# A change to a kernel

A Trainium2 kernel in raw Bass. Each change is traced through the code before it is run; then its result is given, and at the end why.

## The inputs

From the reference program:

~~~python
kernel_name = 'mk_macaron_d2_jaxref_r8_ffe9b1'
~~~

The reference program's inputs, by name, type and shape:

~~~text
L0_attn_x: float32 [4, 1024, 128]
L0_attn_W_in: float32 [128, 1056]
L0_attn_A_log: float32 [32]
L0_attn_dt_bias: float32 [32]
L0_attn_B_norm_bias: float32 [1, 64]
L0_attn_C_norm_bias: float32 [1, 64]
L0_attn_W_out: float32 [256, 128]
L0_ffn_Wg: float32 [128, 8]
L0_ffn_bg: float32 [8]
L0_ffn_W1: float32 [8, 128, 512]
L0_ffn_b1: float32 [8, 512]
L0_ffn_W2: float32 [8, 512, 128]
L0_ffn_b2: float32 [8, 128]
L1_attn_Wq: float32 [128, 128]
L1_attn_bq: float32 [128]
L1_attn_Wk: float32 [128, 128]
L1_attn_bk: float32 [128]
L1_attn_Wv: float32 [128, 128]
L1_attn_bv: float32 [128]
L1_attn_Wo: float32 [128, 128]
L1_attn_bo: float32 [128]
L1_ffn_base_w: float32 [128, 128]
L1_ffn_base_b: float32 [128]
L1_ffn_gate_w: float32 [10, 128]
L1_ffn_lora_A: float32 [8, 16, 128]
L1_ffn_lora_B: float32 [8, 128, 16]
~~~

## The kernel

This version passes the check below. Parts that the changes do not touch are left out, as marked.

~~~python
from contextlib import ExitStack
import numpy as np
import concourse.bass as bass
from concourse import mybir
ALU = mybir.AluOpType
ACT = mybir.ActivationFunctionType
F32 = mybir.dt.float32
F16 = mybir.dt.float16
I32 = mybir.dt.int32
AX_X = mybir.AxisListType.X
P = 128
D = 128
BATCHES, TIME = 4, 1024
TILES = BATCHES * TIME // P
BATCH_TILES = TIME // P
GROUP = 4
GROUPS = TILES // GROUP
# ... lines 18 to 30 left out
class Core:
    def __init__(self, nc, ctx, x_in, consts):
# ... lines 33 to 36 left out
        self.mean = ctx.enter_context(nc.sbuf_tensor("ln_mean", [P, TILES], F32))
        self.rstd = ctx.enter_context(nc.sbuf_tensor("ln_rstd", [P, TILES], F32))
        self.tmp1 = ctx.enter_context(nc.sbuf_tensor("ln_tmp1", [P, TILES], F32))
        self.tmp2 = ctx.enter_context(nc.sbuf_tensor("ln_tmp2", [P, TILES], F32))
# ... lines 41 to 58 left out
    def sem(self, name):
        return self.ctx.enter_context(self.nc.semaphore(name))
# ... lines 61 to 80 left out
    def ln_stats(self, dve, chain, var_ready, rstd_ready, scale):
# ... lines 82 to 86 left out
        half, var = self.tmp1[:, ts], self.tmp2[:, ts]
        v.tensor_tensor(half, even, odd, ALU.subtract).then_inc(chain.sem, 1)
# ... lines 89 to 95 left out
        v.scalar_tensor_tensor(var, half, 0.25, var, ALU.mult, ALU.add).then_inc(var_ready, 1)
# ... lines 97 to 130 left out
class ExpertRows:
    def __init__(self, core):
        nc, E, H = core.nc, Experts.E, Experts.H
# ... lines 134 to 137 left out
        E, HC = Experts.E, Experts.HC
# ... lines 139 to 144 left out
class Experts:
    E, H, HC = 8, 512, 4
    Y_SCALE = 4096.0
    TOP = 16384.0
    def __init__(self, core, ctx, a, consts, shared, layer):
        nc = core.nc
        self.consts, self.layer = consts, layer
        def sb(name, shape, dt=F32):
            return ctx.enter_context(nc.sbuf_tensor(f"experts{self.layer}_{name}", shape, dt))
# ... lines 154 to 184 left out
        self.core, nc = core, core.nc
# ... lines 186 to 220 left out
class Preparation:
    def __init__(self, core, ctx, w):
        self.core, self.w = core, w
        nc = self.nc = core.nc
        def sb(name, shape, dt=F32):
            return ctx.enter_context(nc.sbuf_tensor(f"prep_{name}", shape, dt))
# ... lines 227 to 238 left out
        self.ps = ctx.enter_context(nc.psum_tensor("prep_ps", [P, 512], F32))
# ... lines 240 to 331 left out
def moe_ffn(core, tag, w, combine, after=None):
# ... lines 333 to 335 left out
    E, HC = w.E, w.HC
# ... lines 337 to 344 left out
    with ExitStack() as ctx:
        def sb(name, shape, dt=F32):
            return ctx.enter_context(nc.sbuf_tensor(f"{tag}_{name}", shape, dt))
# ... lines 348 to 352 left out
        with ExitStack() as rctx:
            def rsb(name, shape, dt=F32):
                return rctx.enter_context(nc.sbuf_tensor(f"{tag}_{name}", shape, dt))
            y = rsb("y", [P, YR, GROUP, D])
            yT = rsb("yT", [P, 2, GROUP * P])
# ... lines 358 to 364 left out
            both = rsb("both", [P, E, TILES])
# ... lines 366 to 397 left out
            def hot_free(eng, n):
                if n >= HOT:
                    eng.wait_ge(turned_in, n - HOT + 1)
            def high_is(engine, n):
                k, tile = n % 2, n // 2
# ... lines 403 to 409 stand in the diff
                        prep.pool_ones(pool)
                    g_.memset(go_on[:], 1.0).then_inc(pool_chain, 1)
                    pool.wait_ge(pool_chain, 1)
                    g_.memset(go_on[:, :, 0:1], 0.0).then_inc(front_ready, 1)
                    g_.memset(ends[:, :, 0:4], 0.0).then_inc(front_ready, 1)
                    pool.wait_ge(front_ready, 2)
                    for g in range(GROUPS):
                        tiles = slice(g * GROUP, (g + 1) * GROUP)
# ... lines 418 to 424 left out
                @block.sync
                def _(sp):
# ... lines 427 to 433 left out
                    for q in range(4):
                        part = slice(q * TILES // 4, (q + 1) * TILES // 4)
# ... lines 436 to 441 left out
                @block.vector
                def _(dve):
# ... lines 444 to 456 left out
                    def take_logits(g):
                        tiles = slice(g * GROUP, (g + 1) * GROUP)
# ... lines 459 to 535 left out
                @block.tensor
                def _(pe):
# ... lines 538 to 544 left out
                    def score(g):
# ... lines 546 to 548 left out
                        for j in range(GROUP):
                            ins = t.matmul(ps_l[:, g % 2, j * E:(j + 1) * E], yT[:, g % 2, j * P:(j + 1) * P], w.wg[:],
# ... lines 551 to 585 left out
                @block.scalar
                def _(act):
# ... lines 588 to 595 left out
                    for g in range(GROUPS):
# ... lines 597 to 601 left out
                        s.copy(yT[:, g % 2, :], ps_y[:, g % 2, :]).then_inc(yT_ready, 1)
# ... lines 603 to 608 left out
                    for m in range(len(by_act) + 1):
                        if m < len(by_act):
# ... lines 611 to 613 left out
                            s.activation(far[:, m % 2, :], w.iota[:], ACT.Square, bias=less_low[:, n % 2, n // 2:n // 2 + 1]
                                         ).then_inc(far_ready, 1)
                        if m:
# ... lines 617 to 619 left out
                            s.activation(hot_low[:, n % HOT, :], far[:, (m - 1) % 2, :], ACT.Relu, bias=1.0, scale=-1.0
                                         ).then_inc(low_hot_act, 1)
        SC = w.scales
        with ExitStack() as ectx:
            def esb(name, shape, dt=F32):
                return ectx.enter_context(nc.sbuf_tensor(f"{tag}_{name}", shape, dt))
# ... lines 626 to 632 left out
            ps_o = ectx.enter_context(nc.psum_tensor(f"{tag}_ps_o", [P, 2, 512], F32))
            ps_t = ectx.enter_context(nc.psum_tensor(f"{tag}_ps_t", [P, 2, 1024], F16))
            gathered = w.gathered
            stored = [sem(f"stored{i}") for i in range(RING)]
            ident_ready = sem("ident_ready")
            def load_owners(eng):
                words = [eng.value_load(owner[0:1, n:n + 1], min_val=0, max_val=8 ** 8 - 1) for n in range(WORDS)]
# ... lines 640 to 646 stand in the diff
                        if i >= RING:
                            pool.wait_ge(turned, i - RING + 1)
                        for j in range(BT):
                            n = i * BT + j
                            g_.indirect_dma_start(yg[:, i % RING, j].rearrange("p n d -> p (n d)"), None, w.y_rows.ap(),
                                                  bass.IndirectOffsetOnAxis(ap=index[:, n:n + 1], axis=0)
                                                  ).then_inc(gathered[i % RING], 16)
                @block.tensor
                def _(pe):
# ... lines 656 to 666 left out
                    def first_layer(i):
                        pe.wait_ge(ygT_ready, i + 1)
                        e = bass.ds(owners[i], 1)
                        for c in range(HC):
                            cols = slice(c * P, (c + 1) * P)
# ... lines 672 to 680 left out
                    def second_layer(i):
# ... lines 682 to 684 left out
                        for c in range(HC):
# ... lines 686 to 689 left out
                            for j in range(BT):
                                rows = slice(j * P, (j + 1) * P)
                                o = ps_o[:, i % 2, j * D:(j + 1) * D]
# ... lines 693 to 707 left out
                @block.scalar
                def _(act):
# ... lines 710 to 717 left out
                    def gelu(i):
                        e = owners[i]
                        for c in range(HC):
# ... lines 721 to 724 left out
                            s.activation(hT[:, i % 2, c, :], ps_h[:, i % 2, c, :], ACT.Gelu,
                                         bias=w.b1T[:, bass.ds(e * HC + c, 1)], scale=SC[:, 6:7]).then_inc(h_ready, 1)
# ... lines 727 to 734 left out
                @block.vector
                def _(dve):
                    owners = load_owners(dve)
                    def halves(i):
                        if i >= 2:
                            dve.wait_ge(out_done, i - 1)
                        for n in range(2):
                            part = slice(n * HC // 2, (n + 1) * HC // 2)
# ... lines 743 to 785 left out
class Uses:
    GAP = 0.1
    def __init__(self, banks, full, free, streams):
        self.banks, self.full, self.free, self.place, self.taken = banks, full, free, {}, 0
        self.streams = streams = {name: (start + 1e-4 * n, steps) for n, (name, (start, steps)) in enumerate(streams.items())}
        self.moves, self.move = {name: [] for name in streams}, {}
        read, at, moved = [0.0] * len(banks), {name: 0 for name in streams}, {name: 0.0 for name in streams}
# ... lines 793 to 813 left out
    def take(self, pe, key):
        assert self.place[key] == self.taken, key
        self.taken += 1
        n, b = divmod(self.place[key], len(self.banks))
        if n:
            pe.wait_ge(self.free[b], n)
        return self.banks[b]
    def written(self, ins, key):
        ins.then_inc(self.full[self.place[key] % len(self.banks)], 1)
    def wait(self, eng, key):
        n, b = divmod(self.place[key], len(self.banks))
        eng.wait_ge(self.full[b], n + 1)
        return self.banks[b]
    def read(self, ins, key):
        ins.then_inc(self.free[self.place[key] % len(self.banks)], 1)
    def wait_read(self, eng, key):
        n, b = divmod(self.place[key], len(self.banks))
        eng.wait_ge(self.free[b], n + 1)
# ... lines 832 to 864 left out
class SsmWeights:
    LOADS = 16 * 10
    def __init__(self, core, ctx, a, consts):
        nc, self.a, self.consts = core.nc, a, consts
        def sb(name, shape):
            return ctx.enter_context(nc.sbuf_tensor(f"states_{name}", shape, F32))
        self.H, self.N = a["L0_attn_A_log"].shape[0], a["L0_attn_B_norm_bias"].shape[-1]
# ... lines 872 to 880 left out
    def load(self, sp):
        a, consts, shape = self.a, self.consts, [P, self.N]
        for dst, src in ((self.win[:], a["L0_attn_W_in"]), (self.wout[:], a["L0_attn_W_out"].rearrange("(i p) d -> p i d", p=P)),
                         (self.sums[:], consts["sums"]), (self.shift[:], consts["shift"]), (self.masks[:], consts["masks"]),
                         (self.A_b[:], a["L0_attn_A_log"].unsqueeze(0).broadcast_to([P, self.H])),
                         (self.bias_b[:], a["L0_attn_dt_bias"].unsqueeze(0).broadcast_to([P, self.H])),
# ... lines 887 to 890 left out
def ssm(core, tag, weights, combine):
    core.next_stage()
    nc = core.nc
    NT, H, N, R, PD = BATCH_TILES, 32, 64, 2, 8
    DI = H * PD
# ... lines 896 to 901 left out
    v, s_, t_, g_ = nc.vector, nc.scalar, nc.tensor, nc.gpsimd
    with ExitStack() as ctx:
        def sb(name, shape, dt=F32):
            return ctx.enter_context(nc.sbuf_tensor(f"{tag}_{name}", shape, dt))
# ... lines 906 to 908 left out
        yT = sb("yT", [P, NT * P])
# ... lines 910 to 914 left out
        sm = {n: sb(n, [P, NT, H]) for n in ("u", "e", "dt", "lam", "g", "vn", "w", "ld", "ldf", "thm", "ang",
# ... lines 916 to 919 left out
        outp = sb("outp", [P, SLOTS, 8, H])
        xw = sb("xw", [P, SLOTS, K_X, H])
# ... lines 922 to 934 left out
        bank = ctx.enter_context(nc.psum_tensor(f"{tag}_ps", [P, 4, 512], F32))
        ring = ctx.enter_context(nc.psum_tensor(f"{tag}_ring", [P, 4, 512], F32))
        ps_o = [bank[:, i, :] for i in range(3)]
# ... lines 938 to 941 left out
        S = {n: sem(n) for n in names}
        def slots(g):
            return slice(g % 3 * GROUP, g % 3 * GROUP + GROUP)
# ... lines 945 to 955 left out
        streams = {}
        for g in range(GROUPS):
            streams["g", g] = G_AT[g], [(("g", g, "y"), NORM + 6, NORM + 8)] + [(("g", g, j), NORM + 10 + 1.5 * j, NORM + 12 + 1.5 * j) for j in range(GROUP)]
            streams["x", g] = X_AT[g], [(("x", g, k), step, step + 2) for k, step in widths(g)]
        for b in range(BATCHES):
            streams["c", b] = C_AT[b], [(("c", b, 0), 9, 13.5), (("c", b, 1), 10.5, 14.8), (("c", b, "ang"), 12, 16), (("c", b, "vn"), 13.2, 18.6),
                                        (("c", b, 2), 14, 18), (("c", b, 3), 15.5, 19.3)]
        for n in range(TILES):
            streams["t", n] = K[n], [(("t", n), -18, -16)]
            if n % NT < NT - 1:
                streams["st", n] = K[n], [(("st", n), -0.6, 2.6)]
            streams["u", n] = K[n], [(("u", n), 17.5, 19.5)]
            streams["r", n] = K[n], [(("r", n), 21, 23.5)]
        uses = Uses([ring[:, i, :] for i in range(4)], [sem(f"full{i}") for i in range(4)], [sem(f"free{i}") for i in range(4)], streams)
        def moving(name, stream):
            return 0, uses.moving(name, stream)
        def tile_columns(j):
            return slice(j * P, (j + 1) * P)
        def variances(g, engine, chain):
            ts = slice(g * GROUP, (g + 1) * GROUP)
            even, odd = core.stats[:, ts, 1], core.stats[:, ts, 4]
            half, var, mean = core.tmp1[:, ts], core.tmp2[:, ts], core.mean[:, ts]
            engine.tensor_tensor(half, even, odd, ALU.subtract).then_inc(chain.sem, 1)
# ... lines 979 to 981 left out
            chain.link(engine.tensor_tensor(half, half, half, ALU.mult))
            engine.tensor_scalar(mean, mean, -0.5, None, ALU.mult).then_inc(chain.sem, 1)
            engine.tensor_scalar(half, half, 0.25, None, ALU.mult).then_inc(chain.sem, 1)
            chain.n += 2
            chain.link(engine.tensor_scalar(var, var, 1.0 / D, LN_EPS, ALU.mult, ALU.add))
            engine.tensor_tensor(var, var, half, ALU.add).then_inc(chain.sem, 1)
            chain.n += 1
        def wait_inputs(eng, n):
            g, j = divmod(n, GROUP)
# ... lines 991 to 997 stand in the diff
                    yield NORM + 6
                    pe.wait_ge(S["y_ready"], g + 1)
                    ps = uses.take(pe, ("g", g, "y"))
                    for j in range(GROUP):
                        ins = t_.transpose(ps[:, tile_columns(j)], y[:, j, :], core.ident[:])
                    uses.written(ins, ("g", g, "y"))
                    for j in range(GROUP):
# ... lines 1005 to 1007 left out
                        ps = uses.take(pe, ("g", g, j))
                        uses.written(t_.matmul(ps[:, 0:RAW], yT[:, tile_columns(g % 2 * GROUP + j)], win[:, DI + XR:DP],
                                               start=True, stop=True), ("g", g, j))
                def widen(g):
                    for k, step in widths(g):
                        yield step
                        ps = uses.take(pe, ("x", g, k))
                        for i, j in enumerate([k] if k < 4 else [2 * (k - 4), 2 * (k - 4) + 1]):
                            w = win[:, 0:512] if k < 4 else win[:, 512:768]
                            ins = t_.matmul(ps if k < 4 else ps[:, i * 256:(i + 1) * 256], yT[:, tile_columns(g % 2 * GROUP + j)], w,
                                            start=True, stop=True)
                        uses.written(ins, ("x", g, k))
                def coefficients(b):
                    def decays(n):
                        ps = uses.take(pe, ("c", b, n))
                        for k in range(4):
                            ld = sm["ld" if n >= 2 or k else "ldf"]
                            ins = t_.matmul(ps[:, tile_columns(k)], sums[:, n // 2 * 4 + k, :],
                                            ld[:, n % 2 * GROUP:n % 2 * GROUP + GROUP].rearrange("p t h -> p (t h)"), start=True, stop=True)
                        uses.written(ins, ("c", b, n))
# ... lines 1028 to 1034 left out
                    ps = uses.take(pe, ("c", b, "ang"))
                    t_.matmul(ps[:, 0:256], sums[:, 5, :], flat(sm["thm"][:]), start=True, stop=False, skip_group_check=True)
                    uses.written(t_.matmul(ps[:, H:256], sums[:, 7, :], flat(sm["thx"][:, 0:NT - 1]), start=False, stop=True,
# ... lines 1038 to 1040 left out
                    ps = uses.take(pe, ("c", b, "vn"))
                    vn = flat(sm["vn"][:])
                    t_.matmul(ps[:, 0:256], shift[:, 0, :], vn, start=True, stop=False, skip_group_check=True)
                    uses.written(t_.matmul(ps[:, 0:(NT - 1) * H], shift[:, 1, :], vn[:, H:NT * H], start=False, stop=True,
# ... lines 1045 to 1049 left out
                def turn(n):
                    yield -18
                    pe.wait_ge(S["rot_ready"], n // GROUP + 1)
                    ps = uses.take(pe, ("t", n))
                    q = n % SLOTS
                    t_.transpose(ps[:, 0:P], rot[:, q, 0:2, :].rearrange("p r n -> p (r n)"), core.ident[:])
                    for r in range(R):
                        ins = t_.matmul(ps[r * N:(r + 1) * N, P:2 * P], rot[:, q, 2, :], core.ident[:], start=True, stop=True,
                                        skip_group_check=True)
                    uses.written(ins, ("t", n))
                def dots(n):
# ... lines 1061 to 1065 left out
                    for r in range(R):
# ... lines 1067 to 1069 left out
                        rows, o = slice(r * N, (r + 1) * N), ps_s[:, n % 2, r, :]
                        k, q = bct[rows, n % 2, 0, :], bct[rows, n % 2, 1, :]
                        for m in range(0, P, BLOCK):
                            t_.matmul(o[m:m + 32, 0:32], k[:, m:m + 32], q[:, m:m + 32], start=True, stop=True, skip_group_check=True)
                        for m in (0, 64):
                            t_.matmul(o[m:m + 32, 32:64], k[:, m:m + 32], q[:, m + 32:m + 64], start=True, stop=True, skip_group_check=True)
                        ins = t_.matmul(o[0:64, 64:128], k[:, 0:64], q[:, 64:128], start=True, stop=True, skip_group_check=True)
                        ins.then_inc(S["s_done"], 1)
                def next_state(n):
                    yield -0.6
                    pe.wait_ge(S["x2_ready"], n + 1)
                    ps = uses.take(pe, ("st", n))
                    for r in range(R):
                        ins = t_.matmul(ps[r * N:(r + 1) * N, 0:DI], rot[:, n % SLOTS, r, :], weighed(n, 6, r, slice(0, P)), start=True, stop=True,
                                        skip_group_check=True)
                    uses.written(ins, ("st", n))
                def weighed(n, k, r, rows):
                    return X[rows, n % 2, k, :].rearrange("p (h r d) -> p h r d", h=H, r=R)[:, :, r, :]
                def near_level(n, o, k, x, r, start, stop):
                    for m in range(0, P, BLOCK):
                        rows = slice(m, m + BLOCK)
                        ins = t_.matmul(o[rows], near[rows, n % 2, k, r, :], weighed(n, x, r, rows), start=start, stop=stop,
# ... lines 1092 to 1143 left out
            def _(act):
# ... lines 1145 to 1185 left out
                def coefficients(b):
# ... lines 1187 to 1196 left out
                    s_.activation(sm["u"][:], sm["e"][:], ACT.Ln, bias=1.0).then_inc(S["ln_done"], 1)
                    act.wait_ge(S["lam_exp"], b + 1)
                    s_.activation(sm["el"][:], sm["el"][:], ACT.Ln, bias=1.0).then_inc(S["el_done"], 1)
# ... lines 1200 to 1236 left out
                    s_.activation(sm["cos"][:], sm["cos"][:], ACT.Copy, bias=1.0, scale=-2.0).then_inc(S["sin_ready"], 1)
# ... lines 1238 to 1326 left out
            def _(dve):
# ... lines 1328 to 1331 left out
                def take(g):
                    for j in range(GROUP):
                        yield NORM - 7.5 + 2.46 * j if g < 2 else 5 * j + 11
                        combine.add(dve, g * GROUP + j)
# ... lines 1336 to 1491 left out
                def scale(n):
                    for i in range(3):
# ... lines 1494 to 1497 left out
                        v.tensor_tensor(Y6[:, 2 * i:2 * i + 2].rearrange("p k (h d) -> p (k h) d", h=H),
                                        ps_o[i].rearrange("p (q d) -> p q d", d=PD),
                                        outp[:, n % SLOTS, 2 * i:2 * i + 2, :].rearrange("p k h -> p (k h)").unsqueeze(2)
                                        .broadcast_to([P, 2 * H, PD]), ALU.mult).then_inc(S["scaled"], 1)
# ... lines 1502 to 1518 left out
                for i in range(3):
                    v.memset(ps_o[i], 0.0).then_inc(S["dve_chain"], 1)
# ... lines 1521 to 1530 left out
class Scores:
    CAPS = (2, 2)
    def __init__(self):
        H = TIME // 2
# ... lines 1535 to 1537 left out
        self.works, self.flushes, self.last_work, self.steps = [], {}, {}, GROUPS * 4
# ... lines 1539 to 1572 left out
    def of(self, s):
        return self.pieces[s // 4 % 2]
    def first_work(self, g):
        return min(n for n, (s, _) in enumerate(self.works) if s // 4 == g)
class LastWeights:
    LOADS = 16 * 15
    def __init__(self, core, ctx, a, consts):
        nc, self.a, self.consts = core.nc, a, consts
        def sb(name, shape):
            return ctx.enter_context(nc.sbuf_tensor(f"last_{name}", shape, F32))
# ... lines 1583 to 1586 left out
        self.wqkv = sb("wqkv", [P, 3 * D])
        self.wo = sb("wo", [P, D])
        self.base_b = sb("base_b", [P, D])
        self.bias = sb("bias", [P, 4 * D])
# ... lines 1591 to 1593 left out
        self.turns = [(self.rows[:, n, :], P, self.wqkv[:, n * D:(n + 1) * D] if n < 3 else self.wo[:]) for n in range(4)] + \
            [(self.rows[:, 4, :], P, self.wcat[:, 0:D]), (self.rows[:, 5, :], P, self.wcat[:, D:2 * D]),
             (self.rows[0:self.E, 6, :], self.E, self.wcat[:, 2 * D:2 * D + self.E]), (self.rows[:, 7, :], P, self.lB[:])]
    def load(self, sp):
        a, rows = self.a, self.rows
        for n, x in enumerate("qkvo"):
            sp.dma_start(rows[:, n, :], a[f"L1_attn_W{x}"]).then_inc(self.loaded, 16)
            sp.dma_start(self.bias[:, n * D:(n + 1) * D], a[f"L1_attn_b{x}"].unsqueeze(0).broadcast_to([P, D])).then_inc(self.loaded, 16)
# ... lines 1602 to 1607 left out
def layer1(core, tag, a, out, weights, combine):
# ... lines 1609 to 1614 left out
    H = TIME // 2
    ET, RANK, _ = a["L1_ffn_lora_A"].shape
    E = a["L1_ffn_gate_w"].shape[0]
    PSLOTS = 14
    v, s_, t_, g_ = nc.vector, nc.scalar, nc.tensor, nc.gpsimd
    cut = Scores()
    NW = len(cut.works)
    with ExitStack() as ctx:
        def sb(name, shape, dt=F32):
            return ctx.enter_context(nc.sbuf_tensor(f"{tag}_{name}", shape, dt))
# ... lines 1625 to 1627 left out
        wcat, lB, wqkv, wo, base_b, bias, order, tri = (weights.wcat, weights.lB, weights.wqkv, weights.wo, weights.base_b,
                                                        weights.bias, weights.order, weights.tri)
        T4 = GROUP * D
        y = [sb(f"y{i}", [P, GROUP, D]) for i in range(3)]
        yT = [sb(f"yT{i}", [P, T4]) for i in range(3)]
        z, zw, zwT = ([sb(f"{n}{i}", [P, GROUP, D]) for i in range(2)] for n in ("z", "zw", "zwT"))
        logits, left, eq, key, both = ([sb(f"{n}{i}", [P, GROUP, E]) for i in range(2)] for n in ("logits", "left", "eq", "key", "both"))
        te = [sb(f"te{i}", [P, GROUP, ET]) for i in range(2)]
        top, some = ([sb(f"{n}{i}", [P, GROUP]) for i in range(2)] for n in ("top", "some"))
        qk = sb("qk", [P, 2, GROUP, 2 * D])
# ... lines 1638 to 1644 left out
        oTs = sb("oTs", [P, H])
# ... lines 1646 to 1648 left out
        bank = ctx.enter_context(nc.psum_tensor(f"{tag}_ps", [P, 5, 512], F32))
        bank2 = ctx.enter_context(nc.psum_tensor(f"{tag}_ps2", [P, 3, 512], F32))
        ps_s = [bank[:, 0:2, :], bank[:, 2:4, :]]
        ps_o = bank[:, 4, :]
        names = ("dve_chain pool_chain act_chain const_ready zeroed counted0 counted1 counted2 rstd0 rstd1 rstd2 y0 y1 y2 left0 left1 "
                 "exp0 exp1 zw0 zw1 base0 base1 z0 z1 x1 x2 x3 qk_taken v_taken squared ss_ready norm_ready qn_ready hi_ready split_ready "
                 "s_done e_done m_done pv_done v_staged oT_read o_done projected stored logits0 logits1 rec_ready").split()
        S = {n: sem(n) for n in names}
        def group(g):
            return slice(g * GROUP, (g + 1) * GROUP)
        BEGIN = 70
        M = [BEGIN + cut.first_work(g) for g in range(GROUPS)] + [BEGIN + NW]
        L1_AT = [0, 15] + [M[g] - (76 if g % 2 else 94) for g in range(2, GROUPS)]
        P_AT = [L1_AT[g] + 29 for g in range(GROUPS)]
        LAST_GATHER = [BEGIN + cut.last_work[s, len(cut.of(s)) - 1] + 2.6 for s in range(cut.steps)]
        E_AT = [LAST_GATHER[4 * g + 3] + 6 for g in range(GROUPS)]
        L2_AT = [E_AT[g] + 9 for g in range(GROUPS)]
        W_AT = -12
        streams = {"w": (W_AT, [(("w", 0), 0, 2), (("w", 1), 0.5, 2.5)])}
        streams |= {("o", s): (LAST_GATHER[s], [(("o", s), 3, 5)]) for s in range(cut.steps)}
        for g in range(GROUPS):
# ... lines 1670 to 1680 stand in the diff
                    ps = uses.take(pe, key)
                    for j in range(GROUP):
                        ins = t_.transpose(ps[:, j * P:(j + 1) * P], src[:, j, :], core.ident[:])
                    uses.written(ins, key)
                def multiply(key, srcT, w, width):
                    ps = uses.take(pe, key)
                    for j in range(GROUP):
                        ins = t_.matmul(ps[:, j * width:(j + 1) * width], srcT[:, j * P:(j + 1) * P], w, start=True, stop=True)
                    uses.written(ins, key)
                def lora(i, g):
# ... lines 1691 to 1695 left out
                    multiply((i, g, "base"), yT[2 * i], wcat[:, 0:D], D)
                    yield 10.8
                    multiply((i, g, "z"), yT[2 * i], wcat[:, D:2 * D], D)
                    yield 11.6
                    multiply((i, g, "gate"), yT[2 * i], wcat[:, 2 * D:2 * D + E], E)
# ... lines 1701 to 1704 left out
                    uses.wait_read(pe, (i, g, "zw"))
                    multiply((i, g, "moe"), flat(zwT[i][:]), lB[:], D)
                def heads(g):
                    yield 6
                    pe.wait_ge(S["y1"], g + 1)
# ... lines 1710 to 1718 stand in the diff
                        ps = uses.take(pe, ("p", g, j)).bitcast(F16)
                        for n in range(2 * HG):
                            ins = t_.transpose(ps[:, n * P:(n + 1) * P],
                                               split[:, j, n // HG, n % HG * HG:n % HG * HG + HG].rearrange("p h x d -> p (h x d)"), ident16[:])
                        uses.written(ins, ("p", g, j))
                def scores():
                    for w, (s, visits) in enumerate(cut.works):
                        yield BEGIN + w - 1.1
                        g, hg, b = s // 4, s % 4, s // 8
                        if s % 4 == 0 and w == cut.first_work(g):
                            uses.wait_read(pe, ("p", g, GROUP - 1))
                            uses.wait_read(pe, ("p", g, GROUP - 2))
                        if w >= 2:
                            pe.wait_ge(S["e_done"], cut.exps_done[w - 2])
                        for part in range(2):
                            for i, (f, h) in enumerate(visits):
                                r = slice(h * 32, h * 32 + 32)
                                for kb, q0, width, at in cut.of(s)[f][part:part + 1]:
                                    ins = t_.matmul(ps_s[w % 2][:, i, at:at + width], qkT[r, b % 2, hg, 1, kb * P:(kb + 1) * P],
                                                    qkT[r, b % 2, hg, 0, q0:q0 + width], start=True, stop=True, skip_group_check=True)
                        ins.then_inc(S["s_done"], 1)
                def gathers():
                    for s in range(cut.steps):
                        NF = len(cut.of(s))
                        for f in range(NF):
                            w = cut.last_work[s, f]
                            yield max(BEGIN + w + 2.6, LAST_GATHER[s - 1] + 2.2 if s and f == 0 else 0)
                            pe.wait_ge(S["e_done"], cut.exps_done[w])
                            pe.wait_ge(S["m_done"], cut.masks_done[w])
# ... lines 1748 to 1754 stand in the diff
                                    ins = t_.matmul(ps_o[VP * h:VP * h + VP, q0 % H:q0 % H + width], vs[:, s % 2, kb, h, :],
                                                    probs[:, n % PSLOTS, i, at:at + width],
                                                    start=(f == 0), stop=(f == NF - 1), skip_group_check=True)
                            ins.then_inc(S["pv_done"], 1)
# ... lines 1759 to 1765 stand in the diff
                        uses.written(ins, ("o", s))
                def project(g):
                    yield 1
                    pe.wait_ge(S["o_done"], 4 * g + 4)
                    turn(("e", g, "o"), O[:, g % 2])
                    yield 5
                    uses.wait_read(pe, ("e", g, "o"))
                    multiply(("e", g, "out"), oT, wo[:], D)
                def turn_weights():
                    pe.wait_ge(weights.loaded, weights.LOADS)
                    for half in range(2):
                        yield 0.5 * half
                        ps = uses.take(pe, ("w", half))
                        for n, (src, k, _) in enumerate(weights.turns[4 * half:4 * half + 4]):
                            ins = t_.transpose(ps[:, n * P:n * P + k], src, core.ident[0:k, 0:k])
                        uses.written(ins, ("w", half))
# ... lines 1782 to 1789 left out
            @block.scalar
            def _(act):
                def lora(i, g):
# ... lines 1793 to 1796 left out
                    uses.read(s_.copy(yT[2 * i][:], ps), (i, g, "y"))
# ... lines 1798 to 1801 left out
                    uses.read(s_.copy(flat(z[i][:]), ps), (i, g, "z"))
# ... lines 1803 to 1806 left out
                    uses.read(s_.copy(flat(logits[i][:]), ps[:, 0:GROUP * E]), (i, g, "gate"))
# ... lines 1808 to 1810 left out
                def heads(g):
# ... lines 1812 to 1815 left out
                    uses.read(s_.copy(yT[1][:], ps), ("p", g, "y"))
# ... lines 1817 to 1820 left out
                    s_.activation(sq[:], qk[:, g % 2], ACT.Square).then_inc(S["squared"], 1)
# ... lines 1822 to 1828 left out
                    for j in range(GROUP):
# ... lines 1830 to 1832 left out
                        uses.read(s_.copy(qkT[:, b % 2, :, :, at:at + P].rearrange("p g n c -> p n g c"),
                                          ps.rearrange("p (n g c) -> p n g c", n=2, g=HG)), ("p", g, j))
                def exps():
                    for w, (s, visits) in enumerate(cut.works):
                        yield BEGIN + w
                        act.wait_ge(S["s_done"], w + 1)
                        if w >= PSLOTS:
                            before, read = cut.works[w - PSLOTS]
                            act.wait_ge(S["pv_done"], cut.flushes[before, read[-1][0]])
                        for i, n, width in cut.runs[w]:
                            s_.activation(probs[:, w % PSLOTS, i:i + n, 0:width], ps_s[w % 2][:, i:i + n, 0:width], ACT.Exp,
                                          scale=SCALE / (UNIT * UNIT)).then_inc(S["e_done"], 1)
                def project(g):
# ... lines 1846 to 1849 left out
                    uses.read(s_.copy(oT[:], ps), ("e", g, "o"))
                def turn_weights():
                    for half in range(2):
                        yield 1.8 + 0.5 * half, ("w", half)
                        ps = uses.wait(act, ("w", half))
                        for n, (_, k, dst) in enumerate(weights.turns[4 * half:4 * half + 4]):
                            ins = s_.copy(dst, ps[:, n * P:n * P + k])
                        uses.read(ins, ("w", half))
# ... lines 1858 to 1862 left out
            @block.gpsimd
            def _(pool):
                chain = Chain(pool, S["pool_chain"])
                def norm(i, g):
# ... lines 1867 to 1873 left out
                    half, var, mean = core.tmp1[:, ts], core.tmp2[:, ts], core.mean[:, ts]
                    g_.tensor_tensor(half, even, odd, ALU.subtract).then_inc(chain.sem, 1)
# ... lines 1876 to 1880 left out
                    g_.tensor_scalar(half, half, 0.25, None, ALU.mult).then_inc(chain.sem, 1)
# ... lines 1882 to 1885 left out
                def heads(g):
# ... lines 1887 to 1891 left out
                    for n in range(2):
                        qn = qk[:, g % 2].rearrange("p j (n h d) -> p j n h d", n=2, d=DK)[:, :, n]
# ... lines 1894 to 1896 left out
                def values():
                    for s in range(cut.steps):
                        g, hg, b = s // 4, s % 4, s // 8
                        yield M[0] - 3 if s == 0 else (LAST_GATHER[s - 2] + 0.8 if s >= 2 else M[0] - 2.5) if s % 4 else max(
                            LAST_GATHER[s - 2] + 0.8, uses.at(("p", g), 15.6))
                        if hg == 0:
                            pool.wait_ge(S["v_taken"], g + 1)
                        if s >= 2:
                            pool.wait_ge(S["pv_done"], cut.flushes[s - 2, len(cut.of(s - 2)) - 1])
# ... lines 1906 to 1913 left out
                interleave([(0, values())] + [(L1_AT[g] - 9, fetch(g)) for g in range(GROUPS)] + [(0, uses.moving(("p", g), heads(g))) for g in range(GROUPS)] +
                           [(at[g], norm(i, g)) for i, at in enumerate((L1_AT, P_AT, L2_AT)) for g in range(GROUPS)])
                core.clear(pool)
            @block.vector
            def _(dve):
# ... lines 1919 to 1925 left out
                def count(i, g):
                    for j in range(GROUP):
                        tile = slice(g * GROUP + j, g * GROUP + j + 1)
                        ins = v.bn_stats(flat(core.stats[:, tile, :]), flat(core.x[:, tile, :]))
                    ins.then_inc(S[f"counted{i}"], 1)
                def lora(i, g):
# ... lines 1932 to 1944 left out
                    uses.read(v.scalar_tensor_tensor(xg, ps.rearrange("p (j d) -> p j d", j=GROUP), 0.5, xg, ALU.mult, ALU.add), (i, g, "base"))
# ... lines 1946 to 1979 left out
                    uses.read(v.tensor_copy(flat(zwT[i][:]), ps), (i, g, "zw"))
# ... lines 1981 to 1983 left out
                    uses.read(v.tensor_tensor(xg, xg, ps.rearrange("p (j d) -> p j d", j=GROUP), ALU.add), (i, g, "moe"))
# ... lines 1985 to 1990 left out
                        combine.add(dve, g * GROUP + j)
                def heads(g):
                    b, half = g // 2, g % 2
                    yield 4
                    if g:
# ... lines 1996 to 2011 stand in the diff
                        dve.wait_ge(S["v_staged"], 8 * (b - 1))
                    ins = v.tensor_tensor(V[:, b % 2, half * GROUP:(half + 1) * GROUP].rearrange("p t g h d -> p t (g h) d")[:, :, :, 0:DK],
                                          ps.rearrange("p (t h d) -> p t h d", t=GROUP, d=DK),
                                          bias[:, 2 * D:3 * D].rearrange("p (h d) -> p h d", d=DK).unsqueeze(1)
                                          .broadcast_to([P, GROUP, NH, DK]), ALU.add)
                    uses.read(ins, ("p", g, "v"))
# ... lines 2018 to 2030 left out
                    qkh = qk[:, g % 2].rearrange("p j (h d) -> p (j h) d", d=DK)
                    v.scalar_tensor_tensor(qkh, qkh, UNIT, rt[:].unsqueeze(2).broadcast_to([P, GROUP * 2 * NH, DK]),
                                           ALU.mult, ALU.mult).then_inc(S["qn_ready"], 1)
                    for n in range(2):
                        qn = qk[:, g % 2].rearrange("p j (n h d) -> p j n h d", n=2, d=DK)[:, :, n]
# ... lines 2036 to 2041 left out
                def masks():
                    for w, (s, visits) in enumerate(cut.works):
                        yield BEGIN + w + 1.2
                        if cut.masks[w]:
                            dve.wait_ge(S["e_done"], cut.exps_done[w])
                        for i, n, at, _ in cut.masks[w]:
                            p = probs[:, w % PSLOTS, i:i + n, at:at + P]
                            v.tensor_tensor(p, p, tri[:].unsqueeze(1).broadcast_to([P, n, P]), ALU.mult).then_inc(S["m_done"], 1)
# ... lines 2050 to 2060 stand in the diff
                        dve.wait_ge(S["rec_ready"], s + 1)
                        if hg == 0 and g >= 2:
                            uses.wait(dve, ("e", g - 2, "o"))
                        ins = v.tensor_tensor(O[:, g % 2, :, hg * 32:(hg + 1) * 32].rearrange("p t (h d) -> p t h d", d=DK), o[:, :, :, 0:DK],
                                              rec[:].rearrange("p (t h) -> p t h", h=HG).unsqueeze(3)
                                              .broadcast_to([P, GROUP, HG, DK]), ALU.mult)
                        uses.read(ins, ("o", s))
# ... lines 2068 to 2070 left out
                def project(g):
# ... lines 2072 to 2074 left out
                    uses.read(v.scalar_tensor_tensor(xg, ps.rearrange("p (j d) -> p j d", j=GROUP), 0.5, xg, ALU.mult, ALU.add), ("e", g, "out"))
                    uses.wait_read(dve, ("e", g, "out"))
                    chain.link(v.tensor_tensor(xg, xg, bias[:, 3 * D:4 * D].unsqueeze(1).broadcast_to([P, GROUP, D]), ALU.add))
                    count(2, g)
                dve.wait_ge(weights.loaded, weights.LOADS)
                v.tensor_scalar(bias[:, 3 * D:4 * D], bias[:, 3 * D:4 * D], 0.5, None, ALU.mult).then_inc(chain.sem, 1)
# ... lines 2081 to 2089 left out
            @block.sync
# ... lines 2091 to 2098 left out
        core = Core(nc, ctx, a["L0_attn_x"], consts)
# ... lines 2100 to 2139 left out
~~~

## The check

Each version is built for the chip and then run in the instruction-level simulator with its race detector on. The run must end, and the outputs must be finite and agree with the reference within bounds. A version can fail by a data race, a semaphore race, a deadlock, NaN or inf, wrong values, a read of memory that it has not written, or a refusal by the build. The simulator fills memory that was never written with NaN and refuses most reads of bytes that still belong to an earlier tile.

## Change 1, to the kernel above

~~~diff
--- before.py
+++ after.py
@@ -403,7 +403,7 @@
                 return engine.tensor_scalar(hot_high[:, n % HOT, :], w.iota[:, 0:NB * BT], high_digit[:, k, tile:tile + 1],
                                             w.token[:, tile:tile + 1], ALU.is_equal, ALU.mult)
             index_ready = sem("index_ready")
-            with nc.Block() as block:
+            with nc.Block(no_gpsimd_drain=True) as block:
                 @block.gpsimd
                 def _(pool):
                     if prep:
@@ -640,7 +640,7 @@
                 return [(words[i // 8] >> 3 * (i % 8)) & 7 for i in range(NB)]
             turned, ygT_ready, h_done, h_ready = sem("turned"), sem("ygT_ready"), sem("h_done"), sem("h_ready")
             high_ready, low_ready, out_done, out_ready = sem("high16"), sem("low16"), sem("out_done"), sem("out_ready")
-            with nc.Block() as block:
+            with nc.Block(no_gpsimd_drain=True) as block:
                 @block.gpsimd
                 def _(pool):
                     for i in range(NB):
@@ -991,7 +991,7 @@
             uses.wait_read(eng, ("x", g, j))
             uses.wait_read(eng, ("x", g, 4 + j // 2))
             eng.wait_ge(S["w_ready"], g + 1)
-        with nc.Block() as block:
+        with nc.Block(no_gpsimd_drain=True) as block:
             @block.tensor
             def _(pe):
                 def project(g):
@@ -1670,11 +1670,11 @@
             for i, at in enumerate((L1_AT, L2_AT)):
                 streams[i, g] = at[g], [((i, g, "y"), 6, 8), ((i, g, "base"), 10, 12), ((i, g, "z"), 10.8, 12.8),
                                         ((i, g, "gate"), 11.6, 13.4), ((i, g, "zw"), 21, 23), ((i, g, "moe"), 25, 27)]
-            streams["p", g] = P_AT[g], [(("p", g, "y"), 6, 8), (("p", g, "q"), 10, 12), (("p", g, "k"), 10.8, 12.8), (("p", g, "v"), 11.6, 13.6)] + \
+            streams["p", g] = P_AT[g], [(("p", g, "y"), 6, 8), (("p", g, "qk0"), 10, 12), (("p", g, "qk1"), 10.8, 12.8), (("p", g, "v"), 11.6, 13.6)] + \
                 [(("p", g, j), 32 + 1.2 * j, 34 + 1.2 * j) for j in range(GROUP)]
             streams["e", g] = E_AT[g], [(("e", g, "o"), 1, 3), (("e", g, "out"), 5, 7)]
         uses = Uses([bank2[:, i, :] for i in range(3)], [sem(f"full{i}") for i in range(3)], [sem(f"free{i}") for i in range(3)], streams)
-        with nc.Block() as block:
+        with nc.Block(no_gpsimd_drain=True) as block:
             @block.tensor
             def _(pe):
                 def turn(key, src):
@@ -1710,9 +1710,15 @@
                     turn(("p", g, "y"), y[1])
                     yield 10
                     uses.wait_read(pe, ("p", g, "y"))
-                    for n in range(3):
-                        multiply(("p", g, "qkv"[n]), yT[1], wqkv[:, n * D:(n + 1) * D], D)
-                        yield (10.8, 11.6, 32)[n]
+                    for n in range(2):
+                        ps = uses.take(pe, ("p", g, ("qk0", "qk1")[n]))
+                        for j in range(2):
+                            ins = t_.matmul(ps[:, j * 2 * D:(j + 1) * 2 * D], yT[1][:, (2 * n + j) * P:(2 * n + j + 1) * P], wqkv[:, 0:2 * D],
+                                            start=True, stop=True)
+                        uses.written(ins, ("p", g, ("qk0", "qk1")[n]))
+                        yield (10.8, 11.6)[n]
+                    multiply(("p", g, "v"), yT[1], wqkv[:, 2 * D:3 * D], D)
+                    yield 32
                     pe.wait_ge(S["split_ready"], g + 1)
                     for j in range(GROUP):
                         yield 32 + 1.2 * j
@@ -1748,7 +1754,7 @@
                             if f == 0:
                                 pe.wait_ge(S["v_staged"], s + 1)
                                 if s:
-                                    pe.wait_ge(S["oT_read"], s)
+                                    pe.wait_ge(S["oT_read"], 2 * s)
                             for kb, q0, width, at in cut.of(s)[f]:
                                 for h in range(HG):
                                     n, i = cut.where[s, f, h]
@@ -1759,7 +1765,7 @@
                 def turn_sums():
                     for s in range(cut.steps):
                         yield uses.at(("o", s), 3)
-                        pe.wait_ge(S["oT_read"], s + 1)
+                        pe.wait_ge(S["oT_read"], 2 * s + 2)
                         ps = uses.take(pe, ("o", s))
                         for j in range(GROUP):
                             ins = t_.transpose(ps[:, j * P:(j + 1) * P], oTs[:, j * P:(j + 1) * P], core.ident[:])
@@ -1996,16 +2002,16 @@
                         uses.wait(dve, ("p", g - 1, "y"))
                     normalize(1, g)
                     for n in range(2):
-                        yield 11.8 + 0.8 * n, ("p", g, "qk"[n])
-                        ps = uses.wait(dve, ("p", g, "qk"[n]))
+                        yield 11.8 + 0.8 * n, ("p", g, ("qk0", "qk1")[n])
+                        ps = uses.wait(dve, ("p", g, ("qk0", "qk1")[n]))
                         if g >= 2 and n == 0:
                             dve.wait_ge(S["split_ready"], g - 1)
-                        ins = v.tensor_tensor(qk[:, g % 2, :, n * D:(n + 1) * D], ps.rearrange("p (j d) -> p j d", j=GROUP),
-                                              bias[:, n * D:(n + 1) * D].unsqueeze(1).broadcast_to([P, GROUP, D]), ALU.add)
-                        uses.read(ins, ("p", g, "qk"[n]))
+                        ins = v.tensor_tensor(qk[:, g % 2, 2 * n:2 * n + 2, :], ps.rearrange("p (j d) -> p j d", j=2),
+                                              bias[:, 0:2 * D].unsqueeze(1).broadcast_to([P, 2, 2 * D]), ALU.add)
+                        uses.read(ins, ("p", g, ("qk0", "qk1")[n]))
                     yield 13.4, ("p", g, "v")
-                    uses.wait_read(dve, ("p", g, "q"))
-                    uses.wait_read(dve, ("p", g, "k"))
+                    uses.wait_read(dve, ("p", g, "qk0"))
+                    uses.wait_read(dve, ("p", g, "qk1"))
                     dve.sem_inc(S["qk_taken"], 2)
                     ps = uses.wait(dve, ("p", g, "v"))
                     if b >= 2:
@@ -2050,11 +2056,13 @@
                 def close():
                     for s in range(cut.steps):
                         g, hg = s // 4, s % 4
-                        yield LAST_GATHER[s] + 1.4
-                        dve.wait_ge(S["pv_done"], cut.flushes[s, len(cut.of(s)) - 1])
-                        if s:
-                            uses.wait(dve, ("o", s - 1))
-                        v.tensor_copy(oTs[:], ps_o).then_inc(S["oT_read"], 1)
+                        for half in range(2):
+                            yield LAST_GATHER[s] + (0.2, 1.4)[half]
+                            dve.wait_ge(S["pv_done"], cut.flushes[s, len(cut.of(s)) - 2 + half])
+                            if s:
+                                uses.wait(dve, ("o", s - 1))
+                            queries = slice(half * H // 2, (half + 1) * H // 2)
+                            v.tensor_copy(oTs[:, queries], ps_o[:, queries]).then_inc(S["oT_read"], 1)
                         yield uses.at(("o", s), 4.8)
                         o = uses.wait(dve, ("o", s)).rearrange("p (t h d) -> p t h d", t=GROUP, h=HG)
                         v.reciprocal(rec[:].rearrange("p (t h) -> p t h", h=HG).unsqueeze(3), o[:, :, :, DK:VW]).then_inc(S["rec_ready"], 1)
~~~

### Trace

**Step 1. The hunks in order.**
- Blocks 1 and 2 of `moe_ffn`, and the blocks of `ssm` and `layer1`, become `nc.Block(no_gpsimd_drain=True)`.
- `streams["p", g]`: keys `q`, `k` become `qk0`, `qk1` with the same times (10–12, 10.8–12.8).
- PE `heads`: q and k over four tiles become q+k over two tiles, `[P, 512]` of one ring bank per key. v goes through `multiply`.
- PE `gathers`: the `oT_read` wait goes from `s` to `2 * s`.
- PE `turn_sums`: `s + 1` becomes `2 * s + 2`.
- DVE `heads`: the bias add covers tiles `2n:2n+2` and all 256 columns.
- DVE `close`: one copy of `ps_o` into `oTs` becomes two of 256 columns. The first waits only for flush `NF - 2`.

**Step 2. Names and ring order.** Are the new keys taken in planned order? `take` asserts `self.place[key] == self.taken`. The times per key are unchanged, so qk0 stands where q stood and qk1 where k stood. PE yields: 10, take qk0; 10.8, take qk1; 11.6, `multiply(... "v")`; then 32. The old loop yielded the same numbers after each multiply. Each key has one `written` and one `read`. Printed users of the old names are all renamed.

**Step 3. qk values.** n = 0: j = 0, 1 uses `yT[1][:, 0:128]` and `[:, 128:256]`, with outputs at columns 0:256 and 256:512. n = 1: `(2n + j) * P` gives 256:384 and 384:512, that is, tiles 2 and 3. The right operand `wqkv[:, 0:2 * D]` holds turns 0 and 1, q and k. Each output is 256 fp32 in one 2 KiB bank, and the two groups have disjoint columns, each opened and closed by a single matmul. The second start clears written-bits, not data, and nothing accumulates afterwards.

**Step 4. The DVE side.** `ps.rearrange("p (j d) -> p j d", j=2)` gives `[P, 2, 256]`. The destination `qk[:, g % 2, 2n:2n+2, :]` is `[P, 2, 256]` in a buffer of `[P, 2, 4, 256]`. The bias is `bias[:, 0:2 * D]`, loaded in order q, k, v, o, so columns 0:256 are bq then bk, broadcast over two tiles. Only one operand comes from PSUM. Is all of `qk` written before it is used? `uses.wait_read` on qk0 and qk1 precedes `dve.sem_inc(S["qk_taken"], 2)`, so the consumer sees the same total of 2 per group. The reuse guard `split_ready >= g - 1` sits at n = 0 and precedes n = 1 on the same queue.

**Step 5. Counts of `oT_read`.** s = 0: increments reach 1 and 2, and `turn_sums` waits for 2. s = 1: the gather at f = 0 waits for 2, so both copies of s = 0 have read `ps_o`; the turn waits for 4. s = 31: the gather waits for 62, the turn for 64, the final total. The printed waits all scale. Both copies increment from one strict-FIFO engine, so the full count covers both.

**Step 6. `oTs` reuse.** Half 0 of step s overwrites columns 0:256 of `oTs`, which PE transposes read for s - 1. The line `uses.wait(dve, ("o", s - 1))` is inside the half loop, before the copy, and `full` is incremented by the last transpose. Both halves are held. Could this cycle? Of `oT_read`, the turn for s - 1 needs only `2s`, already issued by DVE earlier in program order, and flush `NF - 2` precedes flush `NF - 1`. The copy at `LAST_GATHER[s] + 0.2` comes after the masks of the last work at `w + 1.2`, against `w + 2.6` for the gather. No cycle shows.

**Step 7. Are columns 0:256 final at flush NF - 2?** The piece builder is in left-out lines. The causal widths for the first half of the queries are 512, 384, 256, 128, sum 1280, which packs into pieces of 512 as 512, 384+128, 256. That is NF = 3 with the 256-wide block last, at queries 256:512. The second half adds four full blocks: 3328 columns, seven fills, again with 256 over. `cut.of(s)[f][part:part+1]` for two parts agrees with at most two blocks per fill. With this packing the last fill touches only `q0 % H` from 256, and half 0 reads finished sums. The printed lines do not prove the order of fills; nothing printed contradicts it.

**Step 8. The bank.** Half 0 is a VectorE read of bank 4, columns 0:256, while PE may write columns 256:512 of it. The Trainium skill's PSUM page says that a TensorE write and a VectorE read of one bank and quadrant at the same time raise a collision even at disjoint columns. Does the check hold the code to that? In `ssm`, `bank` and `ring` take all 8 banks, `ps_o` takes banks 0–2, and `ps_s[:, n % 2, r, :]`, if fp32 with 128 columns, is 2 × 2 × 128 = 512 values, exactly the remaining bank. It is double-buffered inside that bank, and `s_done` rises after every r. That layout only pays when PE writes one part while a reader takes another. The waits beside it are left out, so this is an indication, not a proof. The hazard stays open, by bank only; by bytes the two accesses are disjoint under step 7.

**Step 9. Written-bits and the open group.** Half 0 reads before `stop=True` of the last fill. The PSUM page allows a synchronised read of a partial sum inside a group. The read does not alter the bits, and the next `start` at s + 1 waits for `2 * s + 2` in total. Half 1 waits for flush `NF - 1`, the old condition.

**Step 10. The Pool drain.** What could be left running at block end? In MoE block 1 the printed memsets are awaited by `pool.wait_ge(front_ready, 2)`. In block 2 the gathers increment `gathered[i % RING]`, and `turned` shows that the rows are consumed. In `ssm` and `layer1`, Pool results feed other engines through semaphores. The tails at 418–424 and the body of `core.clear` are left out. The Trainium skill does not say what the flag removes. Every printed Pool result has a completion increment.

**Step 11. Weighing.** The qk regrouping closes in shape, key and count, and the `oT_read` arithmetic closes. The riskiest new access is the half-0 copy from `ps_o` during the last gather. By bytes it is closed by `dve.wait_ge(S["pv_done"], cut.flushes[s, len(cut.of(s)) - 2 + half])`, given the 256-wide last fill. A bank-level complaint is the main remaining danger, and the `ps_s` layout in the passing code speaks against one. The drain flag is a smaller danger. The forecast is a pass, with a data race on `ps_o` as the likeliest alternative.

Verdict before the run: it passes the check (chance of passing: 64 in 100).

### Result

The version failed with a data race.

~~~text
PsumBankConflict: PSUM bank conflict (core 0): PE WRITE(l1_ps) and the earlier DVE READ(l1_ps) both use PSUM bank 4, partitions 0-31, and nothing orders them: the earlier instruction is DVE instruction #1622 and engine PE is only synchronized with DVE instructions through #1620.
Prior Instruction I-29436 : DVE TensorCopy wait:S[l1_pv_done]>=2 out=[dt.float32@l1_oTs_set:[[512, 128], [1, 256]]] in=[dt.float32@l1_ps_set+2048:[[2560, 128], [1, 256]]]  update:S[l1_oT_read]++1
Current Instruction I-23822 :  PE Matmult wait:S[l1_m_done]>=8 out=[dt.float32@l1_ps_set+2304:[[2560, 32], [1, 256]]] in=[dt.float32@l1_probs_set+4096:[[14336, 128], [1, 256]], dt.float32@l1_vs_set+256:[[2048, 128], [1, 32]]] start_tensor_calc=False stop_tensor_calc=True tile_size=(128, 32) tile_position=(0, 0) 
~~~

## Trying a fix

Step 8 left this hazard open: half 0's TensorCopy, DVE #1622, reads bank 4 at +2048 while the last fill's Matmult writes +2304, with PE synchronized only through #1620. PE must wait for half 0's `oT_read` increment, count `2 * s + 1`, before fill `NF - 1`.

~~~diff
--- before.py
+++ after.py
@@ -1756,4 +1756,6 @@
                                 if s:
                                     pe.wait_ge(S["oT_read"], 2 * s)
+                            if f == NF - 1:
+                                pe.wait_ge(S["oT_read"], 2 * s + 1)
                             for kb, q0, width, at in cut.of(s)[f]:
                                 for h in range(HG):
~~~

Count `2 * s + 1` is reached only by half 0 of step s, so its read ends before the last fill writes bank 4. Half 1 follows flush `NF - 1`, hence the new wait, so its increment is safe. The new risk is a cycle: half 0 stands at `LAST_GATHER[s] + 0.2`, and earlier DVE work might need later PE work. Printed hops from PE to DVE are far wider than 0.2. The drain flag was not tested alone. Chance of passing: 80 in 100.

The patched version passed the check.

The pass confirms that the wait for `2 * s + 1` orders half 0's read before the last fill, without a deadlock; the patched version was not run on a chip. It cures the fault and keeps both copies, but gives up the overlap of the first copy with that fill, and later PE work queues behind the wait. "PE must wait" is one choice: a copy held for the last flush is ordered too. The early first copy still relies on columns 0:256 being final at flush `NF - 2`; the piece builder is in left-out lines, and the correct values of the passing run bear this out. The drain flag was not tested alone.

## Why change 1 failed

The rule is in the message ("both use PSUM bank 4 ... and nothing orders them") and in the Trainium skill's PSUM page: two engines on one bank and quadrant must be ordered, disjoint columns included. Before the change, the only copy waited for flush `len(cut.of(s)) - 1`, and the next step's first fill waited for `oT_read`.

A chip would be harmed when the two overlap: the page measures `PSUM_COLLISION` with wrong data read for TensorE writes against VectorE reads. Not run on a chip here.

The trace in hindsight. Step 8 found the very pair, quoted the disjoint-column rule, and then did not apply it. It asked instead whether the check enforces it, and let the `ssm` expression `ps_s[:, n % 2, r, :]` argue against that. The assumption was that a double buffer inside one bank must overlap PE writes with reads; the waits that might order them were never established, so it was no evidence. `ps_o = bank[:, 4, :]`, the `NF - 2` wait and the `if f == 0:` guard on `oT_read` already gave the failure: the last fill's wait on `m_done` covers only masks that DVE issues before the copy, as step 6 places them.

Step 9 leaned on a permitted synchronised read of a partial sum, yet this read was ordered only after earlier fills, not before the last one. Step 11 then closed the access by bytes, though it named the bank-level complaint as the main danger.

Step 7's packing agrees with what the message shows of step 0: wait 2 and a 256-wide write of the last fill at column 256. Step 5's counts of 62 and 64 are right, and stay in the patched version beside the new wait. The drain flag of step 10 and the qk regrouping also remain there, so neither failed this check.

To carry over. When a PSUM evacuation is split so that one half is copied before the accumulation group's last matmul, check every later matmul into that bank against the copy by bank and quadrant: disjoint columns do not separate them, and a wait must order each engine's access against the other's.
